# A change to a kernel

A Trainium2 kernel in Tile for eight cores. Each change is traced through the code before it is run; then its result is given, and at the end why.

## The inputs

From the reference program:

~~~python
kernel_name = 'mk_xattn_seq_d1_seqx_r4_71632c'
~~~

The reference program's inputs, by name, type and shape, before any split over the cores:

~~~text
x: bfloat16 [8, 512, 256]
ctx_1024: bfloat16 [8, 512, 256]
L0_xattn_Wq: bfloat16 [256, 256]
L0_xattn_bq: bfloat16 [256]
L0_xattn_Wk: bfloat16 [256, 256]
L0_xattn_bk: bfloat16 [256]
L0_xattn_Wv: bfloat16 [256, 256]
L0_xattn_bv: bfloat16 [256]
L0_xattn_Wo: bfloat16 [256, 256]
L0_xattn_bo: bfloat16 [256]
L0_xattn_ln1_g: bfloat16 [256]
L0_xattn_ln1_b: bfloat16 [256]
L0_xattn_W1: bfloat16 [256, 1024]
L0_xattn_b1: bfloat16 [1024]
L0_xattn_W2: bfloat16 [1024, 256]
L0_xattn_b2: bfloat16 [256]
L0_xattn_ln2_g: bfloat16 [256]
L0_xattn_ln2_b: bfloat16 [256]
~~~

## The kernel

This version passes the check below.

~~~python
import contextlib
import concourse.bass as bass
import concourse.tile as tile
from concourse import mybir
from concourse.masks import make_identity
from concourse.replica_groups import get_cc_xor_peer_info
F32 = mybir.dt.float32
BF16 = mybir.dt.bfloat16
I32 = mybir.dt.int32
ACT = mybir.ActivationFunctionType
ALU = mybir.AluOpType
ET = mybir.EngineType
S, D, H, DK, FF = 512, 256, 16, 16, 1024
QT = 4
GROUP = [list(range(8))]
N_ARMS = 128
def input_shard_spec():
    b8 = (("core_a", "core_b", "hbm"), None, None)
    return {"x": b8, "ctx_1024": b8}
def kernel(tc, ins, outs):
    nc = tc.nc
    out = outs[0]
    W = {k[len("L0_xattn_"):]: v for k, v in ins.items() if k.startswith("L0_")}
    x, ctx = ins["x"], ins["ctx_1024"]
    with (
        tc.sbuf_pool(name="const", bufs=1) as cp,
        tc.sbuf_pool(name="probs", bufs=8) as pp,
        tc.sbuf_pool(name="work", bufs=2) as wp,
        tc.psum_pool(name="ps_s", bufs=2) as ps_s,
        tc.psum_pool(name="ps_pv", bufs=1) as ps_pv,
        tc.psum_pool(name="ps_m", bufs=3) as ps_m,
    ):
        rows_fed = [0]
        def mm(out_, lhsT, rhs, **kw):
            rows_fed[0] += rhs.free_size() * lhsT.shape[0] // 128
            return nc.tensor.matmul(out_, lhsT, rhs, **kw)
        def tp(out_, in_, idn):
            rows_fed[0] += in_.shape[0]
            return nc.tensor.transpose(out_, in_, idn)
        def const(shape, dt, name):
            return cp.tile(shape, dt, name=name)
        stack = contextlib.ExitStack()
        stack.enter_context(tc.manual_schedule(engines={ET.PE, ET.Activation, ET.Pool, ET.DVE}))
        wq = const([128, 2, D], BF16, "wq")
        wk = const([128, 2, D], BF16, "wk")
        wv = const([128, 2, D], BF16, "wv")
        wo = const([128, 2, D], BF16, "wo")
        w1 = const([128, 2, FF], BF16, "w1")
        w2 = const([128, 8, D], BF16, "w2")
        cT = const([128, 2, S], BF16, "cT")
        xT = const([128, 2, S], BF16, "xT")
        cols_r = const([16, 128], BF16, "cols_r")
        brow = const([128, D], BF16, "brow")
        bvb = const([128, D], BF16, "bvb")
        gb2 = const([128, 2 * D], BF16, "gb2")
        warm = const([128, 512], BF16, "warm")
        nc.vector.memset(warm[:], 0.0)
        nc.vector.memset(brow[:], 0.0)
        ident = const([128, 128], BF16, "ident")
        orow = const([128, 256], BF16, "orow")
        nc.vector.memset(orow[:], 0.0)
        nc.vector.memset(orow[0:1, :], 1.0)
        def kp(w):
            return w[:, :].rearrange("(k p) n -> p k n", p=128)
        def load_all(eng, dst, n):
            eng.dma_start(out=dst, in_=W[n][:].partition_broadcast(128))
        x_sb = const([128, QT - 1, D], BF16, "x_sb")
        bob = const([128, D], BF16, "bob")
        g1b = const([128, D], BF16, "g1b")
        b1b = const([128, D], BF16, "b1b")
        cols_at = {}
        def load_cols_r(eng, n, k):
            at = cols_at[n] = sum(w for _, w in cols_at.values()), k
            eng.dma_start(out=cols_r[at[0]:at[0] + k, :], in_=W[n][:].rearrange("(k p) -> k p", p=128))
        nc.sync.dma_start_transpose(out=cT[:, :, 0:128], in_=ctx[0, 0:128, :])
        nc.scalar.dma_start(out=x_sb[:, 0, :], in_=x[0, 0:128, :])
        nc.scalar.dma_start(out=wk[:], in_=kp(W["Wk"]))
        nc.gpsimd.dma_start(out=wq[:], in_=kp(W["Wq"]))
        make_identity(nc, ident[:])
        pidx = const([128, 1], I32, "pidx")
        nc.gpsimd.iota(pidx[:], pattern=[[0, 1]], base=0, channel_multiplier=1)
        nc.gpsimd.dma_start(out=brow[0:1, :], in_=W["bq"][:].rearrange("(o n) -> o n", o=1))
        nc.gpsimd.dma_start(out=wv[:], in_=kp(W["Wv"]))
        load_all(nc.gpsimd, bvb[:], "bv")
        for src, dst in ((ctx, cT), (x, xT)):
            nc.sync.dma_start_transpose(out=dst[:, :, 128:], in_=src[0, 128:, :])
        for n, k in (("b1", 8), ("b2", 2), ("bo", 2), ("ln1_g", 2), ("ln1_b", 2)):
            load_cols_r(nc.sync, n, k)
        nc.sync.dma_start(out=x_sb[:, 1:, :], in_=x[0, 128:384, :].rearrange("(t p) d -> p t d", p=128))
        load_all(nc.gpsimd, bob[:], "bo")
        nc.sync.dma_start(out=wo[:], in_=kp(W["Wo"]))
        nc.sync.dma_start(out=w1[:], in_=kp(W["W1"]))
        nc.sync.dma_start(out=w2[:], in_=kp(W["W2"]))
        load_all(nc.sync, g1b[:], "ln1_g")
        load_all(nc.sync, b1b[:], "ln1_b")
        load_all(nc.sync, gb2[:, 0:D], "ln2_g")
        load_all(nc.sync, gb2[:, D:], "ln2_b")
        warm_o = const([1, 1], F32, "warm_o")
        nc.scalar.activation(warm_o[:], orow[0:1, 0:1], ACT.Exp)
        nc.vector.tensor_single_scalar(pidx[:], pidx[:], 16, op=ALU.bitwise_and)
        m_odd = const([128, 1], F32, "m_odd")
        m_even = const([128, 1], F32, "m_even")
        nc.vector.tensor_scalar(m_odd[:], pidx[:], 0.0, None, op0=ALU.is_gt)
        nc.vector.tensor_scalar(m_even[:], pidx[:], 0.0, None, op0=ALU.is_equal)
        first = const([128, 128], BF16, "first")
        nc.vector.memset(first[:], 0.0)
        nc.vector.memset(first[0:1, 0:1], 1.0)
        lrow = const([128, H, DK + 1], BF16, "lrow")
        nc.vector.memset(lrow[:], 0.0)
        nc.vector.memset(lrow[:, :, DK:DK + 1], 1.0)
        v_aug = const([128, QT, H, DK + 1], BF16, "v_aug")
        nc.vector.memset(v_aug[:, :, :, DK:DK + 1], 1.0)
        neghalf = const([128, 1], F32, "neghalf")
        nc.vector.memset(neghalf[:], -0.5)
        eps = const([128, 1], F32, "eps")
        nc.vector.memset(eps[:], 1e-5)
        xb = const([128, QT - 1, D], BF16, "xb")
        xbT = const([128, 2, 128], BF16, "xbT")
        kM = const([128, 2, 2, 256], BF16, "kM")
        kT = const([128, 2, S], BF16, "kT")
        qT = const([128, 2, S], BF16, "qT")
        qbd = const([128, 2, 8, 256], BF16, "qbd")
        nc.gpsimd.memset(qbd[:].rearrange("p t h q -> p (t h q)").bitcast(F32), 0.0)
        cols = const([128, 16], F32, "cols")
        b1f = const([128, 8], BF16, "b1f")
        nb1 = const([128, 8], F32, "nb1")
        cc_b = const([128, 2], BF16, "cc_b")
        cbc = const([128, D], BF16, "cbc")
        bcb = const([128, D], BF16, "bcb")
        b2_c, bo_c, g1_c, b1_c = (cols[:, 8 + 2 * i:10 + 2 * i] for i in range(4))
        o_sb = const([128, QT, D], BF16, "o_sb")
        gath = const([128, QT, 7, D], BF16, "gath")
        def layer_norm_stats(y, on_act):
            st = wp.tile([128, 6], F32, tag="st", name="st")
            nc.vector.bn_stats(st[:], y)
            mv = wp.tile([128, 2], F32, tag="mv", name="mv")
            nc.vector.bn_aggr(mv[:], st[:])
            ve = wp.tile([128, 1], F32, tag="ve", name="ve")
            rs = wp.tile([128, 1], F32, tag="rs", name="rs")
            if on_act:
                nc.scalar.activation(rs[:], mv[:, 1:2], ACT.Abs_reciprocal_sqrt, bias=eps[:])
            else:
                nc.gpsimd.tensor_scalar(ve[:], mv[:, 1:2], 1e-5, None, op0=ALU.add)
                nc.gpsimd.tensor_tensor(rs[:], ve[:], neghalf[:], op=ALU.pow)
            return mv[:, 0:1], rs[:]
        halves = [
            (qt, kb, half)
            for qt in range(QT)
            for kb in [qt, *range(qt)]
            for half in range(2)
        ]
        sc_t, p_t, pv_t, masks = {}, {}, {}, {}
        def scores(i):
            qt, kb, half = halves[i]
            qs = slice(qt * 128, (qt + 1) * 128)
            sc = ps_s.tile([128, 2, 4, 128], F32, tag="s", name="sc")
            ks = slice(kb * 128, (kb + 1) * 128)
            if qt < 2:
                for te in range(4):
                    for j in range(2):
                        g = half * 2 + j
                        r = slice(32 * g, 32 * g + 32)
                        mm(sc[:, j, te, :], kM[r, te % 2, te // 2, ks], qT[r, te // 2, qs], start=True, stop=True)
            else:
                for j in range(2):
                    mm(sc[:, j], kT[:, half, ks],
                       qbd[:, half, j * 4:j * 4 + 4, (qt - 2) * 128:(qt - 1) * 128], start=True, stop=True)
            sc_t[i] = sc
        def probs(i):
            qt, kb, half = halves[i]
            p = pp.tile([128, 2, 4, 128], BF16, tag="p", name="p")
            nc.scalar.activation(p[:], sc_t.pop(i)[:], ACT.Exp, scale=0.25)
            p_t[i] = p
        def mask(i):
            qt, kb, half = halves[i]
            if kb == qt:
                pf = p_t[i][:].rearrange("p a b q -> p (a b) q")
                masks[i] = nc.gpsimd.affine_select(
                    out=pf, in_=pf, compare_op=ALU.is_gt, fill=0.0, base=0,
                    pattern=[[0, 8], [1, 128]], channel_multiplier=-1,
                )
        ready = sorted(range(len(halves)), key=lambda i: (halves[i][0], i + (3 if halves[i][0] == halves[i][1] else 1), i))
        ready_at = {i: i + (3 if halves[i][0] == halves[i][1] else 1) for i in ready}
        def values(i):
            qt, kb, half = halves[i]
            if qt not in pv_t:
                pv_t[qt] = ps_pv.tile([128, H, DK + 1], F32, tag="pv", name="pv")
                mm(pv_t[qt][:], (first if qt == 0 else warm[:, 0:128])[:], lrow[:], start=True, stop=False)
            pv, p = pv_t[qt], p_t.pop(i)
            last = i == [r for r in ready if halves[r][0] == qt][-1]
            for j in range(2):
                for te in range(4):
                    h = (te // 2) * 8 + 2 * (half * 2 + j) + te % 2 if qt < 2 else half * 8 + j * 4 + te
                    mm(
                        pv[:, h, :], p[:, j, te, :], v_aug[:, kb, h, :],
                        start=False, stop=last and j == 1 and te == 3,
                    )
            return last
        def tail(qt):
            last_qt = qt == QT - 1
            qs = slice(qt * 128, (qt + 1) * 128)
            pv = pv_t.pop(qt)
            if last_qt:
                nc.scalar.activation(warm_o[:], orow[0:1, 0:1], ACT.Abs_reciprocal_sqrt)
            rec = wp.tile([128, H, 1], F32, tag="rec", name="rec")
            nc.vector.reciprocal(rec[:], pv[:, :, DK:DK + 1])
            cx = wp.tile([128, H, DK], BF16, tag="cx", name="cx")
            nc.vector.tensor_tensor(cx[:], pv[:, :, 0:DK], rec[:].to_broadcast([128, H, DK]), op=ALU.mult)
            yield
            pt = ps_m.tile([128, 2, 128], BF16, tag="m", name="ptc")
            cxf = cx[:].rearrange("p h d -> p (h d)")
            for k in range(2):
                tp(pt[:, k, :], cxf[:, k * 128:(k + 1) * 128], ident[:])
            cxT = wp.tile([128, 2, 128], BF16, tag="cxT", name="cxT")
            if last_qt:
                nc.vector.tensor_copy(cxT[:, 0, :], pt[:, 0, :])
                nc.scalar.copy(cxT[:, 1, :], pt[:, 1, :])
            else:
                nc.vector.tensor_copy(cxT[:], pt[:])
            yield
            y = ps_m.tile([128, D], F32, tag="m", name="y")
            if last_qt:
                for k in range(2):
                    mm(y[:, k * 128:(k + 1) * 128], xbT[:, k, :], ident[:], start=k == 0, stop=False)
            for k in range(2):
                mm(y[:], cxT[:, k, :], wo[:, k, :], start=not last_qt and k == 0, stop=k == 1)
            if last_qt:
                y_sb = y
            else:
                y_sb = wp.tile([128, D], BF16, tag="y_sb", name="y_sb")
                nc.vector.tensor_tensor(y_sb[:], y[:], xb[:, qt, :], op=ALU.add)
            mu, rs = layer_norm_stats(y_sb[:], last_qt)
            yield
            yield
            xh = wp.tile([128, D], BF16, tag="xh", name="xh")
            nc.vector.tensor_scalar(xh[:], y_sb[:], mu, rs, op0=ALU.subtract, op1=ALU.mult)
            yield
            pt2 = ps_m.tile([128, 2, 128], BF16, tag="m", name="pt2")
            for k in range(2):
                tp(pt2[:, k, :], xh[:, k * 128:(k + 1) * 128], ident[:])
            x1T = wp.tile([128, 2, 128], BF16, tag="x1T", name="x1T")
            for k in range(2):
                if last_qt and k:
                    nc.scalar.activation(x1T[:, k, :], pt2[:, k, :], ACT.Identity, scale=g1_c[:, k:k + 1], bias=b1_c[:, k:k + 1])
                else:
                    nc.vector.tensor_scalar(x1T[:, k, :], pt2[:, k, :], g1_c[:, k:k + 1], b1_c[:, k:k + 1], op0=ALU.mult, op1=ALU.add)
            yield
            if not last_qt:
                x1c = wp.tile([128, D], BF16, tag="x1c", name="x1c")
                nc.gpsimd.tensor_tensor(x1c[:], xh[:], g1b[:], op=ALU.mult)
                nc.gpsimd.tensor_tensor(x1c[:], x1c[:], bcb[:], op=ALU.add)
            hT = wp.tile([128, 8, 128], BF16, tag="hT", name="hT")
            for half in range(2):
                ph = ps_m.tile([128, 4, 128], F32, tag="m", name="ph")
                for f4 in range(4):
                    f = half * 4 + f4
                    for k in range(2):
                        mm(ph[:, f4, :], w1[:, k, f * 128:(f + 1) * 128], x1T[:, k, :], start=k == 0, stop=k == 1)
                nc.vector.tensor_tensor(
                    hT[:, half * 4:half * 4 + 4, :], ph[:],
                    nb1[:, half * 4:half * 4 + 4].unsqueeze(2).to_broadcast([128, 4, 128]), op=ALU.max,
                )
                yield
                yield
            z = ps_m.tile([128, D], F32, tag="m", name="z")
            if last_qt:
                mm(z[:], ident[:], cbc[:], start=True, stop=False)
                for k in range(2):
                    mm(z[:, k * 128:(k + 1) * 128], x1T[:, k, :], ident[:], start=False, stop=False)
            for f in range(8):
                mm(z[:], hT[:, f, :], w2[:, f, :], start=not last_qt and f == 0, stop=f == 7)
                if f == 3:
                    yield
                    yield
            t1 = wp.tile([128, D], BF16, tag="t1", name="t1")
            if last_qt:
                mu2, rs2 = layer_norm_stats(z[:], True)
                nc.vector.scalar_tensor_tensor(t1[:], z[:], mu2, gb2[:, 0:D], op0=ALU.subtract, op1=ALU.mult)
                nc.vector.scalar_tensor_tensor(o_sb[:, qt, :], t1[:], rs2, gb2[:, D:], op0=ALU.mult, op1=ALU.add)
                return
            z_sb = wp.tile([128, D], BF16, tag="z_sb", name="z_sb")
            nc.vector.tensor_tensor(z_sb[:], z[:], x1c[:], op=ALU.add)
            mu2, rs2 = layer_norm_stats(z_sb[:], False)
            nc.vector.scalar_tensor_tensor(t1[:], z_sb[:], mu2, gb2[:, 0:D], op0=ALU.subtract, op1=ALU.mult)
            yield
            yield
            nc.vector.scalar_tensor_tensor(o_sb[:, qt, :], t1[:], rs2, gb2[:, D:], op0=ALU.mult, op1=ALU.add)
        def send(cc, slot, q0, q1):
            n = q1 - q0
            for arm in tc.SwitchCoreId([ET.Pool, ET.SP], n=N_ARMS):
                rank = arm.logical % 8
                if rank:
                    to = get_cc_xor_peer_info(arm.logical, rank, node_id_4=arm.node_id_4)
                    for q in range(q0, q1):
                        cc.remote_dma(
                            gath[:, q, rank - 1, :], o_sb[:, q, :], remote_sem=cc.sems[slot],
                            pid=to.peer_pid, routing_id=to.peer_routing_id, dma_engine_mask=to.peer_dma_mask,
                        )
                else:
                    cc.wait_entry_barrier(synchronizes=[])
                    inc = sum(
                        get_cc_xor_peer_info(arm.logical + r, r, node_id_4=arm.node_id_4).peer_dma_mask.bit_count()
                        for r in range(1, 8)
                    )
                    for q in range(q0, q1):
                        nc.sync.dma_start(out=out[0, q * 128:(q + 1) * 128, :], in_=o_sb[:, q, :])
                    cc.wait_inc(cc.sems[slot], inc * n, acquire=[gath[:, q0:q1, :, :]])
                    for q in range(q0, q1):
                        nc.sync.dma_start(
                            out=out[1:8, q * 128:(q + 1) * 128, :].rearrange("r p d -> p r d"), in_=gath[:, q, :, :])
        with stack:
            def dummy(n):
                wps = ps_m.tile([128, 512], F32, tag="m", name="wps")
                for _ in range(n):
                    mm(wps[:], warm[:, 0:128], warm[:], start=True, stop=True)
            def fill(n):
                if n > 0:
                    wps = ps_m.tile([128, 512], F32, tag="m", name="wps")
                    while n > 0:
                        w_ = min(512, -(-n // 64) * 64)
                        mm(wps[:, 0:w_], warm[:, 0:128], warm[:, 0:w_], start=True, stop=True)
                        n -= w_
            def q_proj(ks):
                n = ks.stop - ks.start
                pq = ps_m.tile([128, 2, n], F32, tag="m", name="pq")
                for t in range(2):
                    for k in range(2):
                        mm(pq[:, t, :], wq[:, k, t * 128:(t + 1) * 128], xT[:, k, ks], start=k == 0, stop=False)
                    mm(pq[:, t, :], brow[:, t * 128:(t + 1) * 128], orow[:, 0:n], start=False, stop=True)
                nc.vector.tensor_copy(qT[:, :, ks], pq[:])
            def k_proj(ks):
                pk = ps_m.tile([128, 2, ks.stop - ks.start], F32, tag="m", name="pk")
                for t in range(2):
                    for k in range(2):
                        mm(pk[:, t, :], wk[:, k, t * 128:(t + 1) * 128], cT[:, k, ks], start=k == 0, stop=k == 1)
                return pk
            def kq0():
                ks = slice(0, 128)
                px = ps_m.tile([128, 2, 128], BF16, tag="m", name="px")
                for k in range(2):
                    tp(px[:, k, :], x_sb[:, 0, k * 128:(k + 1) * 128], ident[:])
                nc.vector.tensor_copy(xT[:, :, ks], px[:])
                pk = k_proj(ks)
                nc.vector.tensor_scalar(kM[:, 0, :, ks], pk[:], m_even[:], None, op0=ALU.mult)
                nc.scalar.mul(kM[:, 1, :, ks], pk[:], m_odd[:])
                q_proj(ks)
                nc.vector.tensor_copy(kT[:, :, ks], pk[:])
            def kq1():
                ks = slice(128, 256)
                pk = k_proj(ks)
                nc.vector.tensor_copy(kT[:, :, ks], pk[:])
                nc.vector.tensor_scalar(kM[:, 0, :, ks], kT[:, :, ks], m_even[:], None, op0=ALU.mult)
                nc.vector.tensor_scalar(kM[:, 1, :, ks], kT[:, :, ks], m_odd[:], None, op0=ALU.mult)
                q_proj(ks)
            def q23():
                q_proj(slice(256, 512))
                for h in range(8):
                    r = slice(16 * h, 16 * h + 16)
                    nc.sync.dma_start(out=qbd[r, :, h, :], in_=qT[r, :, 256:])
            def k23():
                ks = slice(256, 512)
                nc.vector.tensor_copy(kT[:, :, ks], k_proj(ks)[:])
            def v_proj(kb):
                pv = ps_m.tile([128, D], F32, tag="m", name="pvp")
                for k in range(2):
                    mm(pv[:], cT[:, k, kb * 128:(kb + 1) * 128], wv[:, k, :], start=k == 0, stop=k == 1)
                nc.vector.tensor_tensor(
                    v_aug[:, kb, :, 0:DK], pv[:].rearrange("p (h d) -> p h d", h=H),
                    bvb[:].rearrange("p (h d) -> p h d", h=H), op=ALU.add)
            def load_cols():
                pc = ps_m.tile([128, 16], BF16, tag="m", name="pc")
                tp(pc[:], cols_r[:], ident[0:16, 0:16])
                nc.vector.tensor_copy(cols[:], pc[:])
                nc.vector.tensor_copy(b1f[:], pc[:, 0:8])
                nc.vector.tensor_scalar(nb1[:], pc[:, 0:8], -1.0, None, op0=ALU.mult)
                for k in range(2):
                    nc.vector.tensor_scalar(xbT[:, k, :], xT[:, k, 384:], bo_c[:, k:k + 1], None, op0=ALU.add)
                nc.gpsimd.tensor_tensor(xb[:], x_sb[:], bob[:].unsqueeze(1).to_broadcast([128, QT - 1, D]), op=ALU.add)
            def fold_b1():
                pc2 = ps_m.tile([128, 2], F32, tag="m", name="pc2")
                for k in range(2):
                    for f in range(8):
                        mm(pc2[:, k:k + 1], w2[:, f, k * 128:(k + 1) * 128], b1f[:, f:f + 1], start=f == 0, stop=f == 7)
                nc.vector.tensor_tensor(cc_b[:], pc2[:], b2_c, op=ALU.add)
            def fold_row():
                pr = ps_m.tile([128, D], F32, tag="m", name="pr")
                for k in range(2):
                    mm(pr[:, k * 128:(k + 1) * 128], cc_b[:, k:k + 1].to_broadcast([128, 128]), ident[:], start=True, stop=True)
                nc.vector.tensor_copy(cbc[:], pr[:])
                nc.gpsimd.tensor_tensor(bcb[:], cbc[:], b1b[:], op=ALU.add)
            dummy(6)
            kq0()
            dummy(1)
            scores(0)
            kq1()
            scores(1)
            extra = {
                0: q23, 1: lambda: (v_proj(0), fill(256)), 2: lambda: (k23(), load_cols()), 3: lambda: (v_proj(1), fill(256)),
                4: lambda: (fill(256), fold_b1()), 5: lambda: fill(512), 6: fold_row, 7: lambda: v_proj(2), 12: lambda: v_proj(3),
            }
            tails = []
            pending = list(ready)
            opens_at = {0: 0}
            def step():
                for t in tails[:]:
                    if next(t, "end") == "end":
                        tails.remove(t)
            def slot(i):
                if i < len(halves):
                    probs(i)
                if i:
                    mask(i - 1)
                if 0 < i < len(halves) - 1:
                    scores(i + 1)
                step()
                if i in extra:
                    extra[i]()
                n = 0
                while pending and max(ready_at[pending[0]], opens_at.get(halves[pending[0]][0], 99)) <= i and (n < 2 or i == len(halves)):
                    q = pending.pop(0)
                    n += 1
                    if values(q):
                        tails.append(tail(halves[q][0]))
                        opens_at[halves[q][0] + 1] = i + 2
                step()
            for i in range(14):
                slot(i)
        tc.hold_ready_signals(GROUP, behind=masks[12].ins)
        with tc.collective(replica_groups=GROUP, shared_outs=[gath[:]], sems=2) as cc:
            with tc.manual_schedule(engines={ET.PE, ET.Activation, ET.Pool, ET.DVE}):
                for i in range(14, len(halves) + 1):
                    slot(i)
                while len(tails) > 1:
                    step()
            send(cc, 0, 0, 3)
            with tc.manual_schedule(engines={ET.PE, ET.Activation, ET.Pool, ET.DVE}):
                while tails:
                    step()
            send(cc, 1, 3, 4)
~~~

## The check

Each version is built for the chip and then run in the instruction-level simulator with its race detector on. The run must end, and the outputs must be finite and agree with the reference within bounds. A version can fail by a data race, a semaphore race, a deadlock, NaN or inf, wrong values, a read of memory that it has not written, or a refusal by the build. The simulator fills memory that was never written with NaN and refuses most reads of bytes that still belong to an earlier tile. Tile gives a tile its slot at its first write; tiles of one tag take their slots in the order in which the code first writes them, while other ready work may be reordered; a deadlock over slots is found when the kernel is built.

## Change 1, to the kernel above

~~~diff
--- before.py
+++ after.py
@@ -90,11 +90,6 @@
         load_all(nc.gpsimd, bob[:], "bo")
         nc.sync.dma_start(out=wo[:], in_=kp(W["Wo"]))
         nc.sync.dma_start(out=w1[:], in_=kp(W["W1"]))
-        nc.sync.dma_start(out=w2[:], in_=kp(W["W2"]))
-        load_all(nc.sync, g1b[:], "ln1_g")
-        load_all(nc.sync, b1b[:], "ln1_b")
-        load_all(nc.sync, gb2[:, 0:D], "ln2_g")
-        load_all(nc.sync, gb2[:, D:], "ln2_b")
         warm_o = const([1, 1], F32, "warm_o")
         nc.scalar.activation(warm_o[:], orow[0:1, 0:1], ACT.Exp)
         nc.vector.tensor_single_scalar(pidx[:], pidx[:], 16, op=ALU.bitwise_and)
@@ -116,7 +111,7 @@
         nc.vector.memset(eps[:], 1e-5)
         xb = const([128, QT - 1, D], BF16, "xb")
         xbT = const([128, 2, 128], BF16, "xbT")
-        kM = const([128, 2, 2, 256], BF16, "kM")
+        kM = const([128, 2, 2, 384], BF16, "kM")
         kT = const([128, 2, S], BF16, "kT")
         qT = const([128, 2, S], BF16, "qT")
         qbd = const([128, 2, 8, 256], BF16, "qbd")
@@ -149,13 +144,14 @@
             for kb in [qt, *range(qt)]
             for half in range(2)
         ]
+        N_ROW_TILED = 8
         sc_t, p_t, pv_t, masks = {}, {}, {}, {}
         def scores(i):
             qt, kb, half = halves[i]
             qs = slice(qt * 128, (qt + 1) * 128)
             sc = ps_s.tile([128, 2, 4, 128], F32, tag="s", name="sc")
             ks = slice(kb * 128, (kb + 1) * 128)
-            if qt < 2:
+            if i < N_ROW_TILED:
                 for te in range(4):
                     for j in range(2):
                         g = half * 2 + j
@@ -190,7 +186,7 @@
             last = i == [r for r in ready if halves[r][0] == qt][-1]
             for j in range(2):
                 for te in range(4):
-                    h = (te // 2) * 8 + 2 * (half * 2 + j) + te % 2 if qt < 2 else half * 8 + j * 4 + te
+                    h = (te // 2) * 8 + 2 * (half * 2 + j) + te % 2 if i < N_ROW_TILED else half * 8 + j * 4 + te
                     mm(
                         pv[:, h, :], p[:, j, te, :], v_aug[:, kb, h, :],
                         start=False, stop=last and j == 1 and te == 3,
@@ -356,10 +352,18 @@
                 q_proj(slice(256, 512))
                 for h in range(8):
                     r = slice(16 * h, 16 * h + 16)
-                    nc.sync.dma_start(out=qbd[r, :, h, :], in_=qT[r, :, 256:])
+                    (nc.gpsimd if h % 2 else nc.sync).dma_start(out=qbd[r, :, h, :], in_=qT[r, :, 256:])
+                nc.sync.dma_start(out=w2[:], in_=kp(W["W2"]))
+                load_all(nc.sync, g1b[:], "ln1_g")
+                load_all(nc.sync, b1b[:], "ln1_b")
+                load_all(nc.sync, gb2[:, 0:D], "ln2_g")
+                load_all(nc.sync, gb2[:, D:], "ln2_b")
             def k23():
                 ks = slice(256, 512)
                 nc.vector.tensor_copy(kT[:, :, ks], k_proj(ks)[:])
+                ks = slice(256, 384)
+                nc.vector.tensor_scalar(kM[:, 0, :, ks], kT[:, :, ks], m_even[:], None, op0=ALU.mult)
+                nc.vector.tensor_scalar(kM[:, 1, :, ks], kT[:, :, ks], m_odd[:], None, op0=ALU.mult)
             def v_proj(kb):
                 pv = ps_m.tile([128, D], F32, tag="m", name="pvp")
                 for k in range(2):
@@ -396,7 +400,7 @@
             scores(1)
             extra = {
                 0: q23, 1: lambda: (v_proj(0), fill(256)), 2: lambda: (k23(), load_cols()), 3: lambda: (v_proj(1), fill(256)),
-                4: lambda: (fill(256), fold_b1()), 5: lambda: fill(512), 6: fold_row, 7: lambda: v_proj(2), 12: lambda: v_proj(3),
+                4: lambda: fill(512), 5: lambda: fill(512), 6: lambda: v_proj(2), 8: fold_b1, 9: fold_row, 12: lambda: v_proj(3),
             }
             tails = []
             pending = list(ready)
~~~

### Trace

1. Hunks in diff order.
 - Hunk 1 removes five sync-queue loads from the preamble: `w2`, `g1b`, `b1b` and both halves of `gb2`.
 - Hunk 2 widens `kM` from 256 to 384 columns.
 - Hunk 3 adds `N_ROW_TILED = 8`; `scores` tests `i < N_ROW_TILED` where it tested `qt < 2`.
 - Hunk 4 makes the same replacement in the head index of `values`.
 - Hunk 5 splits the eight `qbd` copies between the gpsimd and sync queues, puts the five removed loads behind them in `q23`, and makes `k23` write `kM` columns 256 to 383.
 - Hunk 6 alters `extra`: `v_proj(2)` goes from slot 7 to 6, `fold_b1` from 4 to 8, `fold_row` from 6 to 9. Slot 4 keeps only a fill.

2. Index list. `halves` gives qt 0: i = 0, 1; qt 1: 2 to 5; qt 2 with kb order 2, 0, 1: 6 to 11; qt 3 with kb order 3, 0, 1, 2: 12 to 19. So the new bound adds i = 6 and 7, both qt 2 and kb 2, to the row-tiled form.

3. Does `scores(6)` read an unwritten part of `kM`? It reads `kM[r, te % 2, te // 2, 256:384]`, inside the new width. `scores(i + 1)` in slot 5 issues it, while `k23` runs in slot 2 and writes both parity planes of those columns from `kT`. `qT[r, te // 2, 256:384]` comes from `q_proj(slice(256, 512))` in slot 0. The writers come first.

4. Do row tiles share a PSUM bank? `sc` is [2, 4, 128] fp32, 4 KiB, so j selects one of two banks. With half = 0, j = 0 uses rows 0 to 31 and bank 0, and j = 1 uses rows 32 to 63 and bank 1. With half = 1 the rows are 64 to 95 and 96 to 127, again one per bank. The different row tile of the next half goes into the other buffer of tag `s` (bufs 2), and a buffer's reuse is separated by the `Exp` read. No two row tiles meet in one bank.

5. Head numbering. For i = 6, half 0 with j 0 and te 0 to 3 gives h = 0, 1, 8, 9; j 1 gives 2, 3, 10, 11. Half 1 gives 4, 5, 12, 13 and 6, 7, 14, 15. All sixteen heads appear once over i = 6 and 7. For i = 8 the form `half * 8 + j * 4 + te` matches the `qbd` layout used there. `values(q)` passes the half index, so both functions test the same number.

6. Late loads. `g1b` is first read by a tail, and `w2` by `fold_b1` in slot 8 or by a tail's z product. `q23` is traced in slot 0, so these loads are recorded as writers before any such read. `gb2` and `b1b` are likewise read later than slot 0. Nothing reads them in the preamble.

7. `qbd` copies on two queues. The earlier `nc.gpsimd.memset(qbd...)` and the `qT` copy are tracked accesses that both queues' DMAs wait for. The eight destinations have distinct partitions and h. The first read of `qbd` is now `scores(8)`, issued in slot 7.

8. `v_proj(2)` in slot 6 writes `v_aug[:, 2]`. Its first reader is `values(6)`, ready at 6 + 3 = 9. That order holds.

9. The two folds moved later. `fold_row` is the only writer of `cbc` and `bcb`: `nc.vector.tensor_copy(cbc[:], pr[:])` and `nc.gpsimd.tensor_tensor(bcb[:], cbc[:], b1b[:], op=ALU.add)`. The readers outside `fold_row` are `nc.gpsimd.tensor_tensor(x1c[:], x1c[:], bcb[:], op=ALU.add)` in the tails of qt 0 to 2, and `mm(z[:], ident[:], cbc[:], ...)` in the last tail. Which slot does the first tail reach that add in?

10. Start of tail(0). `ready_at[0]` = 3 and `ready_at[1]` = 4, with `opens_at[0]` = 0. Slot 3 runs `values(0)`. Slot 4 runs `values(1)`, which is the last of qt 0, so `tails.append(tail(0))` happens inside slot 4, before that slot's closing `step()`.

11. Advance of tail(0), two steps a slot:
 - slot 4 closing step: `rec`, `cx`, first yield;
 - slot 5 opening step: `ptc`, `cxT`; slot 5 closing step: `y`, statistics;
 - slot 6 opening step: the empty stretch between two yields; slot 6 closing step: `xh`;
 - slot 7 opening step: `pt2`, `x1T`; slot 7 closing step: `x1c` and the first `ph` half.
 So the code issues the `bcb` read at the end of slot 7.

12. The order inside a slot is probs, mask, scores, step, extra, values, step. Before the change `extra[6]` ran `fold_row`, in slot 6, ahead of the read in slot 7. After it `extra[9]` runs `fold_row` two slots after the read. Slot 8 runs only `fold_b1`, which writes `cc_b`.

13. Could scheduling put the writer first? Both the `x1c` add and the `bcb` add are on Pool, and slots 0 to 13 lie in `tc.manual_schedule(engines={ET.PE, ET.Activation, ET.Pool, ET.DVE})`, which names Pool. Dependencies are recorded as instructions are traced, so the later `bcb` write is ordered after the earlier read, not before it. No preamble line sets `bcb`; it is only allocated with `const([128, D], BF16, "bcb")`. The read therefore meets bytes no instruction has written.

14. The other readers. tail(1) and tail(2) start later. The last tail reads `cbc` after slot 9 by far. Only tail(0) is certain to come too early. The other moved operand, `cc_b`, is written in slot 8 and read in slot 9, in order.

15. Weighing. The row-tiled extension, the widened `kM` and the late loads all close. The read of `bcb` in slot 7, ahead of its only write in slot 9, is fixed by code order and is met on every schedule. It should show as a read of never-written memory, either when the builder finds a tile with no write yet or when the simulator reads the NaN-filled bytes. Were it let through as data, NaN would reach `x1c` and then `z_sb`, which is the second candidate. The forecast is failure by an unwritten read.

Verdict before the run: it reads memory that it has not written, or goes out of bounds (chance of passing: 4 in 100).

### Result

The version read memory that it had not written, or went out of bounds.

~~~text
concourse.bass_interp.WorkerFailure: Worker process crashed during simulation: 1 (exit code 1), 2 (exit code 1), 3 (exit code 1), 4 (exit code 1), 5 (exit code 1), 6 (exit code 1), 7 (exit code 1), 8 (exit code 1)
Worker 1 raised RuntimeError: Attempt to read data for sbuf tensor bcb_192 (id: 45) accessed memory that's uninitialized
(The other workers' errors are in this exception's `raised`, and on stderr.)
~~~

## Why change 1 failed

Another version passed the same check. Against the failing version:

~~~diff
--- before.py
+++ after.py
@@ -244,7 +244,6 @@
             if not last_qt:
                 x1c = wp.tile([128, D], BF16, tag="x1c", name="x1c")
                 nc.gpsimd.tensor_tensor(x1c[:], xh[:], g1b[:], op=ALU.mult)
-                nc.gpsimd.tensor_tensor(x1c[:], x1c[:], bcb[:], op=ALU.add)
             hT = wp.tile([128, 8, 128], BF16, tag="hT", name="hT")
             for half in range(2):
                 ph = ps_m.tile([128, 4, 128], F32, tag="m", name="ph")
@@ -267,6 +266,8 @@
                 mm(z[:], hT[:, f, :], w2[:, f, :], start=not last_qt and f == 0, stop=f == 7)
                 if f == 3:
                     yield
+                    if not last_qt:
+                        nc.gpsimd.tensor_tensor(x1c[:], x1c[:], bcb[:], op=ALU.add)
                     yield
             t1 = wp.tile([128, D], BF16, tag="t1", name="t1")
             if last_qt:
@@ -400,7 +401,7 @@
             scores(1)
             extra = {
                 0: q23, 1: lambda: (v_proj(0), fill(256)), 2: lambda: (k23(), load_cols()), 3: lambda: (v_proj(1), fill(256)),
-                4: lambda: fill(512), 5: lambda: fill(512), 6: lambda: v_proj(2), 8: fold_b1, 9: fold_row, 12: lambda: v_proj(3),
+                4: lambda: fill(512), 5: lambda: fill(512), 6: lambda: v_proj(2), 7: fold_b1, 8: fold_row, 12: lambda: v_proj(3),
             }
             tails = []
             pending = list(ready)
~~~

The message names `bcb`, whose only writer is the last line of `fold_row`: `nc.gpsimd.tensor_tensor(bcb[:], cbc[:], b1b[:], op=ALU.add)`. The change moved `fold_row` from `extra[6]` to `extra[9]`.

The first reader is tail(0), appended in slot 4 when `values(1)` returns last. At two steps a slot, stretch 1 runs at the close of slot 4 and stretch 7 at the close of slot 7. Stretch 7 issues `nc.gpsimd.tensor_tensor(x1c[:], x1c[:], bcb[:], op=ALU.add)`, two slots before the writer. The deciding rule comes from the code: both adds are on Pool inside `manual_schedule`, and no earlier line writes `bcb`. In the passing kernel `fold_row` ran in slot 6, one slot ahead of the read.

The repair moves the add to stretch 12, at the opening of slot 10, and `fold_row` to slot 8, so write precedes read: a cure. By the same count the moved add alone would follow slot 9, while slot 8 alone would still trail slot 7 (neither run).

A chip would be harmed: the add would take whatever SBUF held into `x1c`, hence into the output rows of tile 0.

The trace in hindsight. The forecast was right. Steps 9 to 13 decided it: `fold_row` in slot 9 against tail(0)'s read at the close of slot 7. A recount of the stretches gives the trace's slots, and step 14 holds too: tail(1) is appended in slot 7 and reaches the add at the close of slot 10, after slot 9. Step 15 left open whether builder or simulator would object; the message shows the simulator. The passing version keeps the row-tiled `i < N_ROW_TILED`, the wider `kM`, the split `qbd` copies and the late loads, so the closures in steps 3 to 8 agree with that pass under this check.

To carry over. When a change moves the producer of a constant to a later slot of a hand-ordered schedule, count the generator's yields to the slot of its first consumer and compare the two, for the earliest tail first.
